# A change to a kernel

A Trainium2 kernel in raw Bass. Each change is traced through the code before it is run; then its result is given, and at the end why.

## The inputs

From the reference program:

~~~python
kernel_name = 'mk_dlrm_tower_d1_rec_r8_1bae0b'
~~~

The reference program's inputs, by name, type and shape:

~~~text
r_dense_features: float32 [512, 128]
ids: int32 [512, 26]
tbl_0: float32 [1250, 128]
tbl_1: float32 [125000, 128]
tbl_2: float32 [12500, 128]
tbl_3: float32 [1000, 128]
tbl_4: float32 [12500, 128]
tbl_5: float32 [12500, 128]
tbl_6: float32 [1000, 128]
tbl_7: float32 [1250, 128]
tbl_8: float32 [1000, 128]
tbl_9: float32 [1250, 128]
tbl_10: float32 [12500, 128]
tbl_11: float32 [1250, 128]
tbl_12: float32 [12500, 128]
tbl_13: float32 [1000, 128]
tbl_14: float32 [12500, 128]
tbl_15: float32 [12500, 128]
tbl_16: float32 [1000, 128]
tbl_17: float32 [12500, 128]
tbl_18: float32 [12500, 128]
tbl_19: float32 [1000, 128]
tbl_20: float32 [1000, 128]
tbl_21: float32 [1000, 128]
tbl_22: float32 [1000, 128]
tbl_23: float32 [1000, 128]
tbl_24: float32 [1000, 128]
tbl_25: float32 [1000, 128]
W_top1: float32 [607, 512]
b_top1: float32 [512]
W_top2: float32 [512, 256]
b_top2: float32 [256]
W_top3: float32 [256, 1]
~~~

## The kernel

This version passes the check below.

~~~python
import numpy as np
import concourse.bass as bass
from concourse import mybir
from contextlib import ExitStack
F32 = mybir.dt.float32
F32R = mybir.dt.float32r
I32 = mybir.dt.int32
I16 = mybir.dt.int16
ALU = mybir.AluOpType
ACT = mybir.ActivationFunctionType
B, D, NT = 512, 128, 26
ROWS = [1250, 125000, 12500, 1000, 12500, 12500, 1000, 1250, 1000, 1250, 12500, 1250, 12500, 1000,
        12500, 12500, 1000, 12500, 12500, 1000, 1000, 1000, 1000, 1000, 1000, 1000]
N_ONEHOT = 12
PAIRS = N_ONEHOT // 2
SMALL = [f for f in range(NT) if ROWS[f] == 1000]
ONEHOT = SMALL[len(SMALL) - N_ONEHOT:]
GATHERED = [f for f in range(NT) if f not in ONEHOT]
NG = len(GATHERED)
F = NT + 1
SLOTS = [0] + [f + 1 for f in GATHERED + ONEHOT]
TILES = B // 128
LAST = TILES - 1
CHUNK = 4
CHUNKS = [(c, min(c + CHUNK, NG + 1)) for c in range(1, NG + 1, CHUNK)]
NC_T = len(CHUNKS)
R = 8
GRP = 32
HALF = GRP // 2
PIECES = 4
PJ = HALF // PIECES
PAD = 5
NPAIR = F // 2
ZROWS = F + NPAIR
ZI = 9
ZC = F // ZI
ZK = ZI * NPAIR
H1, H2 = 512, 256
N1, N2 = H1 // 128, H2 // 128
COST = {"single": 0.46, "onehot": 0.92, "chunk": 0.5, "gram": 0.5, "dense": 0.5, "fold": 0.4, "top1": 1.36,
        "top2": 0.9, "top3": 0.5}
START, PAIR, FIRST_GATHER, GATHER = 8.5, 7.4, 7.5, 1.3
def schedule():
    steps, done = [], {}
    now = START
    def landed(q):
        tile, c = divmod(q, NC_T)
        return FIRST_GATHER + GATHER * (tile * NG + CHUNKS[c][1] - 1)
    def ready(step):
        kind, t = step[0], step[1]
        if kind == "chunk":
            return landed(t)
        if kind == "gram":
            flips = [done["chunk", q] + 0.9 for q in range(NC_T * t, NC_T * (t + 1))]
            free = done["gram", t - 1, step[2], PIECES - 1] + 0.8 if t else 0
            return max(flips + [free, done["onehot", PAIRS - 1, R - 1] + 2.6])
        if kind == "dense":
            return done["top2", t - 1, step[2]] + 0.8 if 0 < t < LAST else done["onehot", PAIRS - 1, R - 1] + 2.6
        if kind == "fold":
            return done["gram", t, 1, PIECES - 1] + 3.9
        if kind == "top1":
            return done["fold", t] + 0.9
        if kind == "top2":
            return done["top1", t, 1] + 1.0
        if kind == "top3":
            return done["top2", t, 1] + 0.7
    def run(step):
        nonlocal now
        steps.append(step)
        now += COST[step[0]]
        done[step] = now
    chunks = list(range(NC_T * TILES))
    for p in range(PAIRS):
        for step in [("single", i, j) for i in range(2) for j in range(R)] if p == 0 else [("onehot", p, j) for j in range(R)]:
            if chunks and len(chunks) > NC_T * (TILES - 2) and landed(chunks[0]) + 0.5 <= now:
                run(("chunk", chunks.pop(0)))
            if p:
                now = max(now, START + PAIR * p + 0.9 * step[2])
            run(step)
    mlps = [[("dense", t, 0), ("dense", t, 1), ("fold", t), ("top1", t, 0), ("top1", t, 1), ("top2", t, 0), ("top2", t, 1),
             ("top3", t)] for t in range(TILES)]
    order = [s[0] for s in mlps[0]]
    grams = [("gram", t, h, k) for t in range(TILES) for h in range(2) for k in range(PIECES)]
    def may(step):
        kind, t = step[0], step[1]
        if kind == "chunk":
            return not any(g[1] < t // NC_T - 1 for g in grams)
        if kind == "gram":
            return (all(("chunk", q) in done for q in range(NC_T * (t + 1)))
                    and (t < 1 or ("fold", t - 1) in done or step[2:] != (1, PIECES - 1)))
        if kind == "dense":
            return t == 0 or t == LAST and ("gram", t, 1, PIECES - 1) in done or ("top2", t - 1, 1) in done
        if kind == "fold":
            return ("gram", t, 1, PIECES - 1) in done and (t == 0 or ("top1", t - 1, 1) in done)
        if kind == "top1":
            return ("fold", t) in done and ("dense", t, 1) in done and (t == 0 or ("top2", t - 1, 1) in done)
        if kind == "top2":
            return ("top1", t, 1) in done and (t == 0 or ("top3", t - 1) in done)
        return ("top2", t, 1) in done
    while chunks or grams or any(mlps):
        heads = ([("chunk", chunks[0])] if chunks else []) + grams[:1] + [m[0] for m in mlps if m]
        heads = [s for s in heads if may(s)]
        soon = min(max(now, ready(s)) for s in heads)
        step = next(s for s in heads if max(now, ready(s)) <= soon)
        now = max(now, ready(step))
        run(step)
        if step[0] == "chunk":
            chunks.pop(0)
        elif step[0] == "gram":
            grams.pop(0)
        else:
            mlps[step[1]].pop(0)
    return steps
STEPS = schedule()
FLIPS = {step: n + 1 for n, step in enumerate(x for x in STEPS if x[0] == "chunk")}
XG_RING = 6
OH_RING = 8
IDS_RING = 3
WARM_UP = 8
def build(nc, tables, onehot_tables, gather_ids, onehot_ids, dense, w1z, w1d, w2, w3, b1, b2, out):
    with ExitStack() as ctx:
        def sb(name, shape, dt=F32):
            return ctx.enter_context(nc.sbuf_tensor(name, shape, dt))
        def bank(name):
            return ctx.enter_context(nc.psum_tensor(name, [128, 512], F32))
        def sem(name):
            return ctx.enter_context(nc.semaphore(name))
        xT = sb("xT", [128, TILES, 128 * F + PAD])
        tab = sb("tab", [128, 2, 2, R, D])
        tab_ids = sb("tab_ids", [128, IDS_RING, 2 * B], I16)
        th = sb("th", [128, 2, 2, R, D], F32R)
        tl = sb("tl", [128, 2, 2, R, D], F32R)
        oh = sb("oh", [128, OH_RING, 2 * B], F32R)
        xg = sb("xg", [128, XG_RING, CHUNK, D])
        dnT = sb("dnT", [D, B])
        gids = sb("gids", [128, TILES * NG], I32)
        gram_sb = sb("gram_sb", [128, F, GRP])
        zfull = sb("zfull", [128, ZROWS, GRP])
        z = sb("z", [128, ZC * ZK])
        zT = sb("zT", [ZK, ZC, 128])
        w1z_sb = sb("w1z_sb", [ZK, ZC, H1])
        w1d_sb = sb("w1d_sb", [128, 2, H1])
        w2_sb = sb("w2_sb", [128, N1, H2])
        small = sb("small", [128, N2 + N1 + N2])
        w3_sb, b1_sb, b2_sb = small[:, 0:N2], small[:, N2:N2 + N1], small[:, N2 + N1:]
        h1 = sb("h1", [128, N1, 128])
        h2 = sb("h2", [128, N2, 128])
        ident = sb("ident", [128, 128])
        rowno = sb("rowno", [128, R])
        y = sb("y", [1, B])
        acc = [bank(f"acc{i}") for i in range(4)]
        flip = [bank(f"flip{i}") for i in range(2)]
        prod = [bank(f"prod{i}") for i in range(2)]
        fold, last = acc[2], acc[3]
        def hid(t):
            return flip if t == LAST else acc[0:2]
        gids_in, dense_in, w1_in, w2_in, small_in = map(sem, ("gids_in", "dense_in", "w1_in", "w2_in", "small_in"))
        first_in, second_in, first_ids_in = [sem(f"first_in{i}") for i in range(2)], sem("second_in"), sem("first_ids_in")
        tab_in = [sem(f"tab_in{i}") for i in range(2)]
        ids_in = [sem(f"ids_in{i}") for i in range(IDS_RING)]
        xg_in = [sem(f"xg_in{i}") for i in range(XG_RING)]
        ident_zero, ident_ready, rowno_ready = sem("ident_zero"), sem("ident_ready"), sem("rowno_ready")
        th_ready, tl_ready, oh_ready = sem("th_ready"), sem("tl_ready"), sem("oh_ready")
        oh_used, oh_out = sem("oh_used"), sem("oh_out")
        flipped, flip_out = sem("flipped"), sem("flip_out")
        prod_done, prod_out_act, prod_out_dve = sem("prod_done"), sem("prod_out_act"), sem("prod_out_dve")
        pad_ready, turned, z_ready, folded, zT_ready = map(sem, ("pad_ready", "turned", "z_ready", "folded", "zT_ready"))
        wd_ready, dense_ready = sem("wd_ready"), sem("dense_ready")
        top1_done, h1_act, h1_dve = sem("top1_done"), sem("h1_act"), sem("h1_dve")
        top2_done, h2_act, h2_dve = sem("top2_done"), sem("h2_act"), sem("h2_dve")
        top3_done, y_ready, y_out = sem("top3_done"), sem("y_ready"), sem("y_out")
        def gathers_through(q):
            return sum(CHUNKS[k % NC_T][1] - CHUNKS[k % NC_T][0] for k in range(q % XG_RING, q + 1, XG_RING))
        def features(t):
            return xT[:, t, 0:128 * F].rearrange("p (b f) -> p b f", f=F)
        def feature(slot):
            return xT[:, :, 0:128 * F].rearrange("p t (b f) -> p t b f", f=F)[:, :, :, slot]
        def products_out(copy, h):
            return copy(gram_sb[:, :, HALF * h:HALF * h + HALF],
                        prod[h][:, 0:HALF * F].rearrange("p (j f) -> p f j", f=F))
        block = ctx.enter_context(nc.Block())
        @block.sync
        def _(sp):
            sp.dma_start(gids[:, :], gather_ids).then_inc(gids_in, 16)
            for half in range(2):
                rows = slice(R // 2 * half, R // 2 * (half + 1))
                sp.dma_start(tab[:, 0, 0, rows, :], onehot_tables[0][:, rows, :]).then_inc(first_in[half], 16)
            sp.dma_start(tab[:, 0, 1, :, :], onehot_tables[1]).then_inc(second_in, 16)
            for p in range(1, PAIRS):
                if p >= IDS_RING:
                    sp.wait_ge(oh_ready, R * (p - IDS_RING + 1))
                sp.dma_start(tab_ids[:, p % IDS_RING, :],
                             onehot_ids[p:p + 1, :].to_broadcast((128, 2 * B))).then_inc(ids_in[p % IDS_RING], 16)
                if p >= 2:
                    sp.wait_ge(tl_ready, 5 + 2 * (p - 2))
                for i in range(2):
                    sp.dma_start(tab[:, p % 2, i, :, :], onehot_tables[2 * p + i]).then_inc(tab_in[p % 2], 16)
                if p == 2:
                    sp.dma_start(dnT[:, :], dense).then_inc(dense_in, 16)
            sp.dma_start(w1d_sb[:, :, :], w1d).then_inc(w1_in, 16)
            sp.dma_start(w1z_sb[:, :, :], w1z).then_inc(w1_in, 16)
            sp.dma_start(w2_sb[:, :, :], w2).then_inc(w2_in, 16)
            sp.dma_start(w3_sb, w3).then_inc(small_in, 16)
            sp.dma_start(b1_sb, b1).then_inc(small_in, 16)
            sp.dma_start(b2_sb, b2).then_inc(small_in, 16)
            sp.wait_ge(y_ready, TILES)
            sp.dma_start(out, y[:, :]).then_inc(y_out, 16)
            sp.wait_ge(y_out, 16)
        @block.gpsimd
        def _(pool):
            nc.gpsimd.iota(rowno[:, :], [[1, R]], base=0, channel_multiplier=R,
                           allow_small_or_imprecise_dtypes=True).then_inc(rowno_ready, 1)
            nc.gpsimd.memset(ident[:, :], 0.0).then_inc(ident_zero, 1)
            pool.wait_ge(ident_zero, 1)
            nc.gpsimd.affine_select(out=ident[:, :], in_=ident[:, :], compare_op=ALU.not_equal, fill=1.0, base=0,
                                    pattern=[[-1, 128]], channel_multiplier=1).then_inc(ident_ready, 1)
            pool.wait_ge(gids_in, 16)
            for q in range(TILES * NC_T):
                t, (lo, hi) = q // NC_T, CHUNKS[q % NC_T]
                if q >= XG_RING:
                    pool.wait_ge(flipped, FLIPS["chunk", q - XG_RING])
                for s in range(lo, hi):
                    n = t * NG + s - 1
                    pool.indirect_dma_start(xg[:, q % XG_RING, s - lo, :], None, tables[s - 1],
                                            bass.IndirectOffsetOnAxis(ap=gids[:, n:n + 1], axis=0)
                                            ).then_inc(xg_in[q % XG_RING], 16)
        @block.scalar
        def _(act):
            def tables_hi(p):
                act.wait_ge(tab_in[p % 2], 32 * ((p + 1) // 2))
                if p >= 2:
                    act.wait_ge(oh_used, R * (p - 1))
                for i in range(2):
                    nc.scalar.copy(th[:, p % 2, i, :, :], tab[:, p % 2, i, :, :]).then_inc(th_ready, 1)
            act.dma_start(tab_ids[:, 0, :], onehot_ids[0:1, :].to_broadcast((128, 2 * B))).then_inc(first_ids_in, 16)
            for part in range(4):
                rows = slice(R // 4 * part, R // 4 * (part + 1))
                act.wait_ge(first_in[part // 2], 16)
                nc.scalar.copy(th[:, 0, 0, rows, :], tab[:, 0, 0, rows, :]).then_inc(th_ready, 1)
            act.wait_ge(second_in, 16)
            nc.scalar.copy(th[:, 0, 1, :, :], tab[:, 0, 1, :, :]).then_inc(th_ready, 1)
            for step in STEPS:
                kind, t = step[0], step[1]
                if kind in ("single", "onehot"):
                    p, j = (0 if kind == "single" else t), step[2]
                    if j == 0 and (kind == "onehot" or t == 1) and p + 1 < PAIRS:
                        tables_hi(p + 1)
                    if j == R - 1 and (kind == "onehot" or t == 1):
                        act.wait_ge(oh_used, R * (p + 1))
                        for i in range(2):
                            nc.scalar.copy(feature(NG + 1 + 2 * p + i),
                                           acc[2 * (p % 2) + i][:, :].rearrange("p (t b) -> p t b", b=128)).then_inc(oh_out, 1)
                elif kind == "chunk":
                    tile, (lo, hi) = t // NC_T, CHUNKS[t % NC_T]
                    act.wait_ge(flipped, FLIPS[step])
                    nc.scalar.copy(features(tile)[:, :, lo:hi],
                                   flip[FLIPS[step] % 2][:, 0:128 * (hi - lo)].rearrange("p (f b) -> p b f", b=128)
                                   ).then_inc(flip_out, 1)
                elif kind == "gram" and step[2:] == (0, PIECES - 1):
                    act.wait_ge(prod_done, 2 * t + 1)
                    if t:
                        act.wait_ge(turned, t)
                    products_out(nc.scalar.copy, 0).then_inc(prod_out_act, 1)
                elif kind == "top1" and step[2] == 0:
                    if t == 0:
                        act.wait_ge(small_in, 48)
                    act.wait_ge(top1_done, 2 * t + 1)
                    for n in range(2):
                        nc.scalar.activation(h1[:, n, :], hid(t)[0][:, 128 * n:128 * n + 128], ACT.Relu,
                                             bias=b1_sb[:, n:n + 1]).then_inc(h1_act, 1)
                elif kind == "top2" and step[2] == 0:
                    act.wait_ge(top2_done, N2 * t + 1)
                    nc.scalar.activation(h2[:, 0, :], hid(t)[0][:, 0:128], ACT.Relu, bias=b2_sb[:, 0:1]
                                         ).then_inc(h2_act, 1)
                elif kind == "top3":
                    act.wait_ge(top3_done, t + 1)
                    nc.scalar.copy(y[:, 128 * t:128 * t + 128], last[0:1, 0:128]).then_inc(y_ready, 1)
        @block.vector
        def _(dve):
            def table_lo(p, i, part):
                nc.vector.tensor_tensor(tl[:, p % 2, i, part, :], tab[:, p % 2, i, part, :],
                                        th[:, p % 2, i, part, :].bitcast(F32), ALU.subtract).then_inc(tl_ready, 1)
            def onehot_columns(p, j):
                n = R * p + j
                if n >= OH_RING:
                    dve.wait_ge(oh_used, n - OH_RING + 1)
                nc.vector.tensor_scalar(oh[:, n % OH_RING, :], tab_ids[:, p % IDS_RING, :], rowno[:, j:j + 1],
                                        None, ALU.is_equal).then_inc(oh_ready, 1)
            nc.vector.memset(xT[:, :, 128 * F:], 0.0).then_inc(pad_ready, 1)
            dve.wait_ge(rowno_ready, 1)
            dve.wait_ge(first_ids_in, 16)
            for part in range(4):
                for j in range(R // 4 * part, R // 4 * (part + 1)):
                    onehot_columns(0, j)
                dve.wait_ge(th_ready, part + 1)
                table_lo(0, 0, slice(R // 4 * part, R // 4 * (part + 1)))
            dve.wait_ge(th_ready, 5)
            table_lo(0, 1, slice(0, R))
            for p in range(1, PAIRS):
                if p >= 2:
                    dve.wait_ge(oh_used, R * (p - 1))
                for i in range(2):
                    dve.wait_ge(th_ready, 5 + 2 * (p - 1) + i + 1)
                    table_lo(p, i, slice(0, R))
                dve.wait_ge(ids_in[p % IDS_RING], 16 * (p // IDS_RING + (p % IDS_RING > 0)))
                for j in range(R):
                    onehot_columns(p, j)
            dve.wait_ge(dense_in, 16)
            nc.vector.tensor_copy(feature(0), dnT[:, :].rearrange("p (t b) -> p t b", b=128)).then_inc(dense_ready, 1)
            dve.wait_ge(w1_in, 32)
            nc.vector.tensor_tensor(w1d_sb[:, 0, :], w1d_sb[:, 0, :], w1d_sb[:, 1, :], ALU.add).then_inc(wd_ready, 1)
            for step in STEPS:
                kind, t = step[0], step[1]
                if kind == "gram" and step[2:] == (1, PIECES - 1):
                    dve.wait_ge(prod_done, 2 * t + 2)
                    products_out(nc.vector.tensor_copy, 1).then_inc(prod_out_dve, 1)
                    dve.wait_ge(prod_out_act, t + 1)
                    dve.wait_ge(prod_out_dve, t + 1)
                    nc.vector.transpose(zfull[:, 0:F, :], gram_sb[:, :, :])
                    nc.vector.transpose(zfull[:, F:ZROWS, :], gram_sb[:, 0:NPAIR, :]).then_inc(turned, 1)
                    dve.wait_ge(turned, t + 1)
                    if t:
                        dve.wait_ge(folded, t)
                    pairs = bass.AP(zfull, GRP, [[ZROWS * GRP, 128], [(GRP + 1) * ZI, ZC], [GRP, NPAIR], [GRP + 1, ZI]])
                    nc.vector.tensor_copy(z[:, :].rearrange("p (c k i) -> p c k i", c=ZC, i=ZI), pairs
                                          ).then_inc(z_ready, 1)
                elif kind == "fold":
                    dve.wait_ge(folded, t + 1)
                    nc.vector.tensor_copy(zT[:, :, :].rearrange("p c b -> p (c b)"), fold[0:ZK, 0:128 * ZC]
                                          ).then_inc(zT_ready, 1)
                elif kind == "top1" and step[2] == 1:
                    if t == 0:
                        dve.wait_ge(small_in, 48)
                    dve.wait_ge(top1_done, 2 * t + 2)
                    for n in range(2, N1):
                        nc.vector.tensor_scalar(h1[:, n, :], hid(t)[1][:, 128 * (n - 2):128 * (n - 1)], b1_sb[:, n:n + 1],
                                                0.0, ALU.add, ALU.max).then_inc(h1_dve, 1)
                elif kind == "top2" and step[2] == 1:
                    dve.wait_ge(top2_done, N2 * t + 2)
                    nc.vector.tensor_scalar(h2[:, 1, :], hid(t)[1][:, 0:128], b2_sb[:, 1:2], 0.0,
                                            ALU.add, ALU.max).then_inc(h2_dve, 1)
        @block.tensor
        def _(pe):
            def onehot_matmuls(p, i, j):
                n = R * p + j
                out_i = acc[2 * (p % 2) + i][:, :]
                one = oh[:, n % OH_RING, B * i:B * i + B]
                nc.tensor.matmul(out_i, th[:, p % 2, i, j, :], one, start=(j == 0), stop=False)
                return nc.tensor.matmul(out_i, tl[:, p % 2, i, j, :], one, start=False, stop=(j == R - 1))
            pe.wait_ge(ident_ready, 1)
            for _ in range(WARM_UP):
                nc.tensor.matmul(prod[0][:, 0:128], ident[:, :], ident[:, :], start=True, stop=True)
            for step in STEPS:
                kind, t = step[0], step[1]
                if kind == "single":
                    j = step[2]
                    pe.wait_ge(tl_ready, 5 if t else j // (R // 4) + 1)
                    if t == 0:
                        pe.wait_ge(oh_ready, j + 1)
                    done = onehot_matmuls(0, t, j)
                    if t == 1:
                        done.then_inc(oh_used, 1)
                elif kind == "onehot":
                    j = step[2]
                    if j == 0:
                        pe.wait_ge(tl_ready, 5 + 2 * t)
                        if t >= 2:
                            pe.wait_ge(oh_out, 2 * (t - 1))
                    pe.wait_ge(oh_ready, R * t + j + 1)
                    onehot_matmuls(t, 0, j)
                    onehot_matmuls(t, 1, j).then_inc(oh_used, 1)
                elif kind == "chunk":
                    tile, (lo, hi) = t // NC_T, CHUNKS[t % NC_T]
                    pe.wait_ge(xg_in[t % XG_RING], 16 * gathers_through(t))
                    if FLIPS[step] > 2:
                        pe.wait_ge(flip_out, FLIPS[step] - 2)
                    for s in range(lo, hi):
                        done = nc.tensor.transpose(flip[FLIPS[step] % 2][:, 128 * (s - lo):128 * (s - lo) + 128],
                                                   xg[:, t % XG_RING, s - lo, :], ident[:, :])
                    done.then_inc(flipped, 1)
                elif kind == "gram":
                    h, k = step[2:]
                    if h == 0 and k == 0:
                        pe.wait_ge(flip_out, FLIPS["chunk", NC_T * (t + 1) - 1])
                        if t == 0:
                            pe.wait_ge(oh_out, N_ONEHOT)
                            pe.wait_ge(dense_ready, 1)
                            pe.wait_ge(pad_ready, 1)
                    if t and k == 0:
                        pe.wait_ge(prod_out_dve if h else prod_out_act, t)
                    for j in range(PJ * k, PJ * k + PJ):
                        for s in range(4):
                            f0 = F * (GRP * s + HALF * h + j)
                            done = nc.tensor.matmul(prod[h][GRP * s:GRP * s + GRP, F * j:F * j + F],
                                                    xT[:, t, f0:f0 + GRP], xT[:, t, f0:f0 + F], start=True, stop=True)
                    if k == PIECES - 1:
                        done.then_inc(prod_done, 1)
                elif kind == "dense":
                    i = step[2]
                    if t == 0:
                        pe.wait_ge(oh_out, N_ONEHOT)
                        pe.wait_ge(w1_in, 32)
                        pe.wait_ge(wd_ready, 1)
                    elif t == LAST:
                        pe.wait_ge(flip_out, len(FLIPS))
                    else:
                        pe.wait_ge(h2_dve if i else h2_act, t)
                    for n in range(2):
                        nc.tensor.matmul(hid(t)[i][:, 128 * n:128 * n + 128],
                                         w1d_sb[:, 0, 128 * (2 * i + n):128 * (2 * i + n) + 128],
                                         dnT[:, 128 * t:128 * t + 128], start=(n == 0), stop=False, skip_group_check=True)
                elif kind == "fold":
                    if t == 0:
                        pe.wait_ge(oh_out, N_ONEHOT)
                    else:
                        pe.wait_ge(zT_ready, t)
                    pe.wait_ge(z_ready, t + 1)
                    for c in range(ZC):
                        done = nc.tensor.transpose(fold[0:ZK, 128 * c:128 * c + 128], z[:, ZK * c:ZK * c + ZK], ident[:, :])
                    done.then_inc(folded, 1)
                elif kind == "top1":
                    i = step[2]
                    if i == 0:
                        pe.wait_ge(zT_ready, t + 1)
                    for n in range(2):
                        for c in range(ZC):
                            done = nc.tensor.matmul(hid(t)[i][:, 128 * n:128 * n + 128],
                                                    w1z_sb[:, c, 128 * (2 * i + n):128 * (2 * i + n) + 128], zT[:, c, :],
                                                    start=False, stop=(c == ZC - 1), skip_group_check=True)
                    done.then_inc(top1_done, 1)
                elif kind == "top2":
                    m = step[2]
                    if t == 0:
                        pe.wait_ge(w2_in, 16)
                    for n in range(N1):
                        if m == 0 and n % 2 == 0:
                            pe.wait_ge(h1_dve if n else h1_act, 2 * t + 2)
                        done = nc.tensor.matmul(hid(t)[m][:, 0:128], w2_sb[:, n, 128 * m:128 * m + 128],
                                                h1[:, n, :], start=(n == 0), stop=(n == N1 - 1))
                    done.then_inc(top2_done, 1)
                elif kind == "top3":
                    if t == 0:
                        pe.wait_ge(small_in, 48)
                    else:
                        pe.wait_ge(y_ready, t)
                    pe.wait_ge(h2_act, t + 1)
                    pe.wait_ge(h2_dve, t + 1)
                    for m in range(N2):
                        done = nc.tensor.matmul(last[0:1, 0:128], w3_sb[:, m:m + 1], h2[:, m, :],
                                                start=(m == 0), stop=(m == N2 - 1))
                    done.then_inc(top3_done, 1)
def pair_rows():
    i0, i1 = np.triu_indices(F, k=1)
    row = {(a, b): D + n for n, (a, b) in enumerate(zip(i0.tolist(), i1.tolist()))}
    rows = []
    for c in range(ZC):
        for k in range(NPAIR):
            for i in range(ZI):
                a, b = SLOTS[ZI * c + i], SLOTS[(ZI * c + i + 1 + k) % F]
                rows.append(row[min(a, b), max(a, b)])
    return np.array(rows)
def kernel(**inputs):
    import concourse.bacc as _bacc
    from concourse import mybir as _mybir
    from concourse.bass_utils import run_bass_kernel_spmd as _run
    a = {n: np.asarray(v) for n, v in inputs.items()}
    ids = np.ascontiguousarray(a["ids"]).reshape(TILES, 128, NT)
    dense = a["r_dense_features"].T
    one = np.zeros((N_ONEHOT, 128 * R, D), np.float32)
    for i, f in enumerate(ONEHOT):
        one[i, :ROWS[f]] = a[f"tbl_{f}"]
    W1 = a["W_top1"]
    w1z = W1[pair_rows()]
    arrays = {f"table_{f}": a[f"tbl_{f}"] for f in GATHERED}
    arrays["onehot_tables"] = one.reshape(N_ONEHOT, 128, R, D)
    arrays["gather_ids"] = ids[:, :, GATHERED].transpose(1, 0, 2).reshape(128, TILES * NG)
    arrays["onehot_ids"] = ids.view(np.int16).reshape(B, NT, 2)[:, ONEHOT, 0].T.reshape(PAIRS, 2 * B)
    arrays["dense"] = dense
    arrays["w1z"] = w1z.reshape(ZC, ZK, H1).transpose(1, 0, 2)
    arrays["w1d"] = np.stack([W1[:D], W1[-D:]], axis=1)
    arrays["w2"] = a["W_top2"].reshape(N1, 128, H2).transpose(1, 0, 2)
    arrays["w3"] = a["W_top3"].reshape(N2, 128).T
    arrays["b1"] = a["b_top1"].reshape(N1, 128).T
    arrays["b2"] = a["b_top2"].reshape(N2, 128).T
    arrays = {n: np.ascontiguousarray(v) for n, v in arrays.items()}
    nc = _bacc.Bacc("TRN2", target_bir_lowering=False, num_devices=1)
    ap = {n: nc.dram_tensor(n, v.shape, _mybir.dt.from_np(v.dtype), kind="ExternalInput").ap()
          for n, v in arrays.items()}
    out = nc.dram_tensor("out", (1, B), _mybir.dt.float32, kind="ExternalOutput").ap()
    build(nc, [ap[f"table_{f}"] for f in GATHERED], *(ap[n] for n in (
        "onehot_tables", "gather_ids", "onehot_ids", "dense", "w1z", "w1d", "w2", "w3", "b1", "b2")), out)
    r = _run(nc, [arrays], core_ids=[0])
    return r.results[0]["out"].reshape(B, 1)
~~~

## The check

Each version is built for the chip and then run in the instruction-level simulator with its race detector on. The run must end, and the outputs must be finite and agree with the reference within bounds. A version can fail by a data race, a semaphore race, a deadlock, NaN or inf, wrong values, a read of memory that it has not written, or a refusal by the build. The simulator fills memory that was never written with NaN and refuses most reads of bytes that still belong to an earlier tile. The race detector takes semaphore waits and drains, with what follows from them, as order. Queue order serves between TensorE's matmuls and transposes, except in the row-tile case below; on another engine it does not order a compute instruction's write after an earlier compute instruction's read, whatever the distance. It also counts as data races, when nothing orders them, two engines on one PSUM bank and 32-partition quadrant, reads included; two matmuls from different row tiles of one tiling mode into one bank and quadrant; and two Pool instructions in which different Q7 cores both read or both write the same 16 partitions, the cores being counted from each operand's start partition. A wait on an engine's compute instruction covers its earlier compute instructions. Most reads of SBUF or PSUM bytes last written under another tensor's name are refused, padding included.

## Change 1, to the kernel above

~~~diff
--- before.py
+++ after.py
@@ -11,10 +11,15 @@
 B, D, NT = 512, 128, 26
 ROWS = [1250, 125000, 12500, 1000, 12500, 12500, 1000, 1250, 1000, 1250, 12500, 1250, 12500, 1000,
         12500, 12500, 1000, 12500, 12500, 1000, 1000, 1000, 1000, 1000, 1000, 1000]
-N_ONEHOT = 12
+SMALL = [f for f in range(NT) if ROWS[f] == 1000]
+MEDIUM = [f for f in range(NT) if ROWS[f] == 1250]
+ONEHOT = SMALL + MEDIUM[2:]
+N_ONEHOT = len(ONEHOT)
 PAIRS = N_ONEHOT // 2
-SMALL = [f for f in range(NT) if ROWS[f] == 1000]
-ONEHOT = SMALL[len(SMALL) - N_ONEHOT:]
+RP = [-(-max(ROWS[f] for f in ONEHOT[2 * p:2 * p + 2]) // 128) for p in range(PAIRS)]
+R, RMAX = RP[0], max(RP)
+JOFF = [sum(RP[:p]) for p in range(PAIRS + 1)]
+DOFF = [sum(r - 1 for r in RP[1:p]) + (RP[0] if p else 0) for p in range(PAIRS + 1)]
 GATHERED = [f for f in range(NT) if f not in ONEHOT]
 NG = len(GATHERED)
 F = NT + 1
@@ -24,7 +29,6 @@
 CHUNK = 4
 CHUNKS = [(c, min(c + CHUNK, NG + 1)) for c in range(1, NG + 1, CHUNK)]
 NC_T = len(CHUNKS)
-R = 8
 GRP = 32
 HALF = GRP // 2
 PIECES = 4
@@ -39,7 +43,7 @@
 N1, N2 = H1 // 128, H2 // 128
 COST = {"single": 0.46, "onehot": 0.92, "chunk": 0.5, "gram": 0.5, "dense": 0.5, "fold": 0.4, "top1": 1.36,
         "top2": 0.9, "top3": 0.5}
-START, PAIR, FIRST_GATHER, GATHER = 8.5, 7.4, 7.5, 1.3
+START, ROW, FIRST_GATHER, GATHER = 8.5, 0.96, 7.5, 1.35
 def schedule():
     steps, done = [], {}
     now = START
@@ -53,9 +57,9 @@
         if kind == "gram":
             flips = [done["chunk", q] + 0.9 for q in range(NC_T * t, NC_T * (t + 1))]
             free = done["gram", t - 1, step[2], PIECES - 1] + 0.8 if t else 0
-            return max(flips + [free, done["onehot", PAIRS - 1, R - 1] + 2.6])
+            return max(flips + [free, done["onehot", PAIRS - 1, RP[-1] - 1] + 1.6])
         if kind == "dense":
-            return done["top2", t - 1, step[2]] + 0.8 if 0 < t < LAST else done["onehot", PAIRS - 1, R - 1] + 2.6
+            return done["top2", t - 1, step[2]] + 0.8 if 0 < t < LAST else done["onehot", PAIRS - 1, RP[-1] - 1] + 1.6
         if kind == "fold":
             return done["gram", t, 1, PIECES - 1] + 3.9
         if kind == "top1":
@@ -71,11 +75,11 @@
         done[step] = now
     chunks = list(range(NC_T * TILES))
     for p in range(PAIRS):
-        for step in [("single", i, j) for i in range(2) for j in range(R)] if p == 0 else [("onehot", p, j) for j in range(R)]:
+        for step in [("single", i, j) for i in range(2) for j in range(R)] if p == 0 else [("onehot", p, j) for j in range(RP[p])]:
             if chunks and len(chunks) > NC_T * (TILES - 2) and landed(chunks[0]) + 0.5 <= now:
                 run(("chunk", chunks.pop(0)))
             if p:
-                now = max(now, START + PAIR * p + 0.9 * step[2])
+                now = max(now, START + ROW * (JOFF[p] + step[2]))
             run(step)
     mlps = [[("dense", t, 0), ("dense", t, 1), ("fold", t), ("top1", t, 0), ("top1", t, 1), ("top2", t, 0), ("top2", t, 1),
              ("top3", t)] for t in range(TILES)]
@@ -113,8 +117,8 @@
     return steps
 STEPS = schedule()
 FLIPS = {step: n + 1 for n, step in enumerate(x for x in STEPS if x[0] == "chunk")}
-XG_RING = 6
-OH_RING = 8
+XG_RING = 5
+OH_RING = 7
 IDS_RING = 3
 WARM_UP = 8
 def build(nc, tables, onehot_tables, gather_ids, onehot_ids, dense, w1z, w1d, w2, w3, b1, b2, out):
@@ -126,10 +130,10 @@
         def sem(name):
             return ctx.enter_context(nc.semaphore(name))
         xT = sb("xT", [128, TILES, 128 * F + PAD])
-        tab = sb("tab", [128, 2, 2, R, D])
+        tab = sb("tab", [128, 2, 2, RMAX, D])
         tab_ids = sb("tab_ids", [128, IDS_RING, 2 * B], I16)
-        th = sb("th", [128, 2, 2, R, D], F32R)
-        tl = sb("tl", [128, 2, 2, R, D], F32R)
+        th = sb("th", [128, 2, 2, RMAX, D], F32R)
+        tl = sb("tl", [128, 2, 2, RMAX, D], F32R)
         oh = sb("oh", [128, OH_RING, 2 * B], F32R)
         xg = sb("xg", [128, XG_RING, CHUNK, D])
         dnT = sb("dnT", [D, B])
@@ -146,9 +150,11 @@
         h1 = sb("h1", [128, N1, 128])
         h2 = sb("h2", [128, N2, 128])
         ident = sb("ident", [128, 128])
-        rowno = sb("rowno", [128, R])
+        rowno = sb("rowno", [128, R + RMAX])
+        rowneg = sb("rowneg", [128, 2])
         y = sb("y", [1, B])
-        acc = [bank(f"acc{i}") for i in range(4)]
+        wide = [ctx.enter_context(nc.psum_tensor(f"wide{i}", [128, 1024], F32)) for i in range(2)]
+        acc = [wide[i // 2][:, 512 * (i % 2):512 * (i % 2) + 512] for i in range(4)]
         flip = [bank(f"flip{i}") for i in range(2)]
         prod = [bank(f"prod{i}") for i in range(2)]
         fold, last = acc[2], acc[3]
@@ -161,6 +167,7 @@
         xg_in = [sem(f"xg_in{i}") for i in range(XG_RING)]
         ident_zero, ident_ready, rowno_ready = sem("ident_zero"), sem("ident_ready"), sem("rowno_ready")
         th_ready, tl_ready, oh_ready = sem("th_ready"), sem("tl_ready"), sem("oh_ready")
+        rowneg_ready, distance, oh_act = sem("rowneg_ready"), sem("distance"), sem("oh_act")
         oh_used, oh_out = sem("oh_used"), sem("oh_out")
         flipped, flip_out = sem("flipped"), sem("flip_out")
         prod_done, prod_out_act, prod_out_dve = sem("prod_done"), sem("prod_out_act"), sem("prod_out_dve")
@@ -173,8 +180,11 @@
             return sum(CHUNKS[k % NC_T][1] - CHUNKS[k % NC_T][0] for k in range(q % XG_RING, q + 1, XG_RING))
         def features(t):
             return xT[:, t, 0:128 * F].rearrange("p (b f) -> p b f", f=F)
-        def feature(slot):
-            return xT[:, :, 0:128 * F].rearrange("p t (b f) -> p t b f", f=F)[:, :, :, slot]
+        def feature(lo, hi):
+            return xT[:, :, 0:128 * F].rearrange("p t (b f) -> p t b f", f=F)[:, :, :, lo:hi]
+        def rows_of(p, j):
+            k = j if RP[p] == R else R + j
+            return rowno[:, k:k + 1]
         def products_out(copy, h):
             return copy(gram_sb[:, :, HALF * h:HALF * h + HALF],
                         prod[h][:, 0:HALF * F].rearrange("p (j f) -> p f j", f=F))
@@ -185,16 +195,18 @@
             for half in range(2):
                 rows = slice(R // 2 * half, R // 2 * (half + 1))
                 sp.dma_start(tab[:, 0, 0, rows, :], onehot_tables[0][:, rows, :]).then_inc(first_in[half], 16)
-            sp.dma_start(tab[:, 0, 1, :, :], onehot_tables[1]).then_inc(second_in, 16)
+            sp.dma_start(tab[:, 0, 1, 0:R, :], onehot_tables[1]).then_inc(second_in, 16)
             for p in range(1, PAIRS):
                 if p >= IDS_RING:
-                    sp.wait_ge(oh_ready, R * (p - IDS_RING + 1))
+                    sp.wait_ge(oh_ready, DOFF[p - IDS_RING + 1])
+                    if p > IDS_RING:
+                        sp.wait_ge(oh_act, p - IDS_RING)
                 sp.dma_start(tab_ids[:, p % IDS_RING, :],
                              onehot_ids[p:p + 1, :].to_broadcast((128, 2 * B))).then_inc(ids_in[p % IDS_RING], 16)
                 if p >= 2:
                     sp.wait_ge(tl_ready, 5 + 2 * (p - 2))
                 for i in range(2):
-                    sp.dma_start(tab[:, p % 2, i, :, :], onehot_tables[2 * p + i]).then_inc(tab_in[p % 2], 16)
+                    sp.dma_start(tab[:, p % 2, i, 0:RP[p], :], onehot_tables[2 * p + i]).then_inc(tab_in[p % 2], 16)
                 if p == 2:
                     sp.dma_start(dnT[:, :], dense).then_inc(dense_in, 16)
             sp.dma_start(w1d_sb[:, :, :], w1d).then_inc(w1_in, 16)
@@ -208,7 +220,9 @@
             sp.wait_ge(y_out, 16)
         @block.gpsimd
         def _(pool):
-            nc.gpsimd.iota(rowno[:, :], [[1, R]], base=0, channel_multiplier=R,
+            nc.gpsimd.iota(rowno[:, 0:R], [[1, R]], base=0, channel_multiplier=R,
+                           allow_small_or_imprecise_dtypes=True).then_inc(rowno_ready, 1)
+            nc.gpsimd.iota(rowno[:, R:], [[1, RMAX]], base=0, channel_multiplier=RMAX,
                            allow_small_or_imprecise_dtypes=True).then_inc(rowno_ready, 1)
             nc.gpsimd.memset(ident[:, :], 0.0).then_inc(ident_zero, 1)
             pool.wait_ge(ident_zero, 1)
@@ -229,27 +243,43 @@
             def tables_hi(p):
                 act.wait_ge(tab_in[p % 2], 32 * ((p + 1) // 2))
                 if p >= 2:
-                    act.wait_ge(oh_used, R * (p - 1))
+                    act.wait_ge(oh_used, JOFF[p - 1])
                 for i in range(2):
-                    nc.scalar.copy(th[:, p % 2, i, :, :], tab[:, p % 2, i, :, :]).then_inc(th_ready, 1)
+                    nc.scalar.copy(th[:, p % 2, i, 0:RP[p], :], tab[:, p % 2, i, 0:RP[p], :]).then_inc(th_ready, 1)
+            def last_onehot(p):
+                n = JOFF[p + 1] - 1
+                act.wait_ge(ids_in[p % IDS_RING], 16 * (p // IDS_RING + (p % IDS_RING > 0)))
+                if n >= OH_RING:
+                    act.wait_ge(oh_used, n - OH_RING + 1)
+                k = RP[p] != R
+                nc.scalar.activation(oh[:, n % OH_RING, :], tab_ids[:, p % IDS_RING, :], ACT.Abs,
+                                     bias=rowneg[:, k:k + 1]).then_inc(distance, 1)
+                act.wait_ge(distance, p)
+                nc.scalar.activation(oh[:, n % OH_RING, :], oh[:, n % OH_RING, :].bitcast(F32), ACT.Relu,
+                                     bias=1.0, scale=-1.0).then_inc(oh_act, 1)
             act.dma_start(tab_ids[:, 0, :], onehot_ids[0:1, :].to_broadcast((128, 2 * B))).then_inc(first_ids_in, 16)
             for part in range(4):
                 rows = slice(R // 4 * part, R // 4 * (part + 1))
                 act.wait_ge(first_in[part // 2], 16)
                 nc.scalar.copy(th[:, 0, 0, rows, :], tab[:, 0, 0, rows, :]).then_inc(th_ready, 1)
             act.wait_ge(second_in, 16)
-            nc.scalar.copy(th[:, 0, 1, :, :], tab[:, 0, 1, :, :]).then_inc(th_ready, 1)
+            nc.scalar.copy(th[:, 0, 1, 0:R, :], tab[:, 0, 1, 0:R, :]).then_inc(th_ready, 1)
+            act.wait_ge(rowno_ready, 2)
+            nc.scalar.mul(rowneg[:, 0:1], rowno[:, R - 1:R], -1.0).then_inc(rowneg_ready, 1)
+            nc.scalar.mul(rowneg[:, 1:2], rowno[:, R + RMAX - 1:R + RMAX], -1.0).then_inc(rowneg_ready, 1)
+            act.wait_ge(rowneg_ready, 2)
             for step in STEPS:
                 kind, t = step[0], step[1]
                 if kind in ("single", "onehot"):
                     p, j = (0 if kind == "single" else t), step[2]
                     if j == 0 and (kind == "onehot" or t == 1) and p + 1 < PAIRS:
                         tables_hi(p + 1)
-                    if j == R - 1 and (kind == "onehot" or t == 1):
-                        act.wait_ge(oh_used, R * (p + 1))
-                        for i in range(2):
-                            nc.scalar.copy(feature(NG + 1 + 2 * p + i),
-                                           acc[2 * (p % 2) + i][:, :].rearrange("p (t b) -> p t b", b=128)).then_inc(oh_out, 1)
+                    if j == RP[p] - 1 and (kind == "onehot" or t == 1):
+                        if p + 1 < PAIRS:
+                            last_onehot(p + 1)
+                        act.wait_ge(oh_used, JOFF[p + 1])
+                        nc.scalar.copy(feature(NG + 1 + 2 * p, NG + 3 + 2 * p),
+                                       wide[p % 2][:, :].rearrange("p (i t b) -> p t b i", i=2, b=128)).then_inc(oh_out, 1)
                 elif kind == "chunk":
                     tile, (lo, hi) = t // NC_T, CHUNKS[t % NC_T]
                     act.wait_ge(flipped, FLIPS[step])
@@ -281,13 +311,13 @@
                 nc.vector.tensor_tensor(tl[:, p % 2, i, part, :], tab[:, p % 2, i, part, :],
                                         th[:, p % 2, i, part, :].bitcast(F32), ALU.subtract).then_inc(tl_ready, 1)
             def onehot_columns(p, j):
-                n = R * p + j
+                n = JOFF[p] + j
                 if n >= OH_RING:
                     dve.wait_ge(oh_used, n - OH_RING + 1)
-                nc.vector.tensor_scalar(oh[:, n % OH_RING, :], tab_ids[:, p % IDS_RING, :], rowno[:, j:j + 1],
+                nc.vector.tensor_scalar(oh[:, n % OH_RING, :], tab_ids[:, p % IDS_RING, :], rows_of(p, j),
                                         None, ALU.is_equal).then_inc(oh_ready, 1)
             nc.vector.memset(xT[:, :, 128 * F:], 0.0).then_inc(pad_ready, 1)
-            dve.wait_ge(rowno_ready, 1)
+            dve.wait_ge(rowno_ready, 2)
             dve.wait_ge(first_ids_in, 16)
             for part in range(4):
                 for j in range(R // 4 * part, R // 4 * (part + 1)):
@@ -298,15 +328,15 @@
             table_lo(0, 1, slice(0, R))
             for p in range(1, PAIRS):
                 if p >= 2:
-                    dve.wait_ge(oh_used, R * (p - 1))
+                    dve.wait_ge(oh_used, JOFF[p - 1])
                 for i in range(2):
                     dve.wait_ge(th_ready, 5 + 2 * (p - 1) + i + 1)
-                    table_lo(p, i, slice(0, R))
+                    table_lo(p, i, slice(0, RP[p]))
                 dve.wait_ge(ids_in[p % IDS_RING], 16 * (p // IDS_RING + (p % IDS_RING > 0)))
-                for j in range(R):
+                for j in range(RP[p] - 1):
                     onehot_columns(p, j)
             dve.wait_ge(dense_in, 16)
-            nc.vector.tensor_copy(feature(0), dnT[:, :].rearrange("p (t b) -> p t b", b=128)).then_inc(dense_ready, 1)
+            nc.vector.tensor_copy(feature(0, 1), dnT[:, :].rearrange("p (t b i) -> p t b i", b=128, i=1)).then_inc(dense_ready, 1)
             dve.wait_ge(w1_in, 32)
             nc.vector.tensor_tensor(w1d_sb[:, 0, :], w1d_sb[:, 0, :], w1d_sb[:, 1, :], ALU.add).then_inc(wd_ready, 1)
             for step in STEPS:
@@ -342,11 +372,11 @@
         @block.tensor
         def _(pe):
             def onehot_matmuls(p, i, j):
-                n = R * p + j
-                out_i = acc[2 * (p % 2) + i][:, :]
+                n = JOFF[p] + j
+                out_i = acc[2 * (p % 2) + i]
                 one = oh[:, n % OH_RING, B * i:B * i + B]
                 nc.tensor.matmul(out_i, th[:, p % 2, i, j, :], one, start=(j == 0), stop=False)
-                return nc.tensor.matmul(out_i, tl[:, p % 2, i, j, :], one, start=False, stop=(j == R - 1))
+                return nc.tensor.matmul(out_i, tl[:, p % 2, i, j, :], one, start=False, stop=(j == RP[p] - 1))
             pe.wait_ge(ident_ready, 1)
             for _ in range(WARM_UP):
                 nc.tensor.matmul(prod[0][:, 0:128], ident[:, :], ident[:, :], start=True, stop=True)
@@ -365,8 +395,11 @@
                     if j == 0:
                         pe.wait_ge(tl_ready, 5 + 2 * t)
                         if t >= 2:
-                            pe.wait_ge(oh_out, 2 * (t - 1))
-                    pe.wait_ge(oh_ready, R * t + j + 1)
+                            pe.wait_ge(oh_out, t - 1)
+                    if j < RP[t] - 1:
+                        pe.wait_ge(oh_ready, DOFF[t] + j + 1)
+                    else:
+                        pe.wait_ge(oh_act, t)
                     onehot_matmuls(t, 0, j)
                     onehot_matmuls(t, 1, j).then_inc(oh_used, 1)
                 elif kind == "chunk":
@@ -383,7 +416,7 @@
                     if h == 0 and k == 0:
                         pe.wait_ge(flip_out, FLIPS["chunk", NC_T * (t + 1) - 1])
                         if t == 0:
-                            pe.wait_ge(oh_out, N_ONEHOT)
+                            pe.wait_ge(oh_out, PAIRS)
                             pe.wait_ge(dense_ready, 1)
                             pe.wait_ge(pad_ready, 1)
                     if t and k == 0:
@@ -398,7 +431,7 @@
                 elif kind == "dense":
                     i = step[2]
                     if t == 0:
-                        pe.wait_ge(oh_out, N_ONEHOT)
+                        pe.wait_ge(oh_out, PAIRS)
                         pe.wait_ge(w1_in, 32)
                         pe.wait_ge(wd_ready, 1)
                     elif t == LAST:
@@ -411,7 +444,7 @@
                                          dnT[:, 128 * t:128 * t + 128], start=(n == 0), stop=False, skip_group_check=True)
                 elif kind == "fold":
                     if t == 0:
-                        pe.wait_ge(oh_out, N_ONEHOT)
+                        pe.wait_ge(oh_out, PAIRS)
                     else:
                         pe.wait_ge(zT_ready, t)
                     pe.wait_ge(z_ready, t + 1)
@@ -466,13 +499,13 @@
     a = {n: np.asarray(v) for n, v in inputs.items()}
     ids = np.ascontiguousarray(a["ids"]).reshape(TILES, 128, NT)
     dense = a["r_dense_features"].T
-    one = np.zeros((N_ONEHOT, 128 * R, D), np.float32)
+    arrays = {f"table_{f}": a[f"tbl_{f}"] for f in GATHERED}
     for i, f in enumerate(ONEHOT):
-        one[i, :ROWS[f]] = a[f"tbl_{f}"]
+        one = np.zeros((128 * RP[i // 2], D), np.float32)
+        one[:ROWS[f]] = a[f"tbl_{f}"]
+        arrays[f"onehot_{f}"] = one.reshape(128, RP[i // 2], D)
     W1 = a["W_top1"]
     w1z = W1[pair_rows()]
-    arrays = {f"table_{f}": a[f"tbl_{f}"] for f in GATHERED}
-    arrays["onehot_tables"] = one.reshape(N_ONEHOT, 128, R, D)
     arrays["gather_ids"] = ids[:, :, GATHERED].transpose(1, 0, 2).reshape(128, TILES * NG)
     arrays["onehot_ids"] = ids.view(np.int16).reshape(B, NT, 2)[:, ONEHOT, 0].T.reshape(PAIRS, 2 * B)
     arrays["dense"] = dense
@@ -487,7 +520,7 @@
     ap = {n: nc.dram_tensor(n, v.shape, _mybir.dt.from_np(v.dtype), kind="ExternalInput").ap()
           for n, v in arrays.items()}
     out = nc.dram_tensor("out", (1, B), _mybir.dt.float32, kind="ExternalOutput").ap()
-    build(nc, [ap[f"table_{f}"] for f in GATHERED], *(ap[n] for n in (
-        "onehot_tables", "gather_ids", "onehot_ids", "dense", "w1z", "w1d", "w2", "w3", "b1", "b2")), out)
+    build(nc, [ap[f"table_{f}"] for f in GATHERED], [ap[f"onehot_{f}"] for f in ONEHOT], *(ap[n] for n in (
+        "gather_ids", "onehot_ids", "dense", "w1z", "w1d", "w2", "w3", "b1", "b2")), out)
     r = _run(nc, [arrays], core_ids=[0])
     return r.results[0]["out"].reshape(B, 1)
~~~

### Trace

**Step 1. The hunks, in order.**
- Constants: `ONEHOT = SMALL + MEDIUM[2:]`; new `RP`, `R, RMAX`, `JOFF`, `DOFF`.
- Schedule: `ROW` replaces `PAIR`, `GATHER` becomes 1.35, and loops over `RP[p]` replace loops over `R`.
- `XG_RING` goes 6 to 5 and `OH_RING` 8 to 7.
- `tab`, `th`, `tl` take `RMAX`; `rowno` grows; `rowneg` is new.
- PSUM: two `wide` tensors of two banks each, with `acc` as views of them.
- Semaphores `rowneg_ready`, `distance`, `oh_act` are new; `feature(lo, hi)` and `rows_of` are new or changed.
- SP: id-ring waits by `DOFF` and `oh_act`; table DMAs of `0:RP[p]`.
- Pool: two `iota` instructions.
- ScalarE: `last_onehot`, the `rowneg` multiplies, one wide evacuation per pair.
- VectorE: `JOFF`, `rows_of`, `RP[p] - 1` columns for p >= 1, a four-dimensional dense copy.
- TensorE: `JOFF`; waits on `oh_act`; `oh_out` counted per pair.
- Host: one padded array per one-hot table.

**Step 2. Constants by hand.** `SMALL` is 3, 6, 8, 13, 16, 19 to 25, which is 12 tables. `MEDIUM` is 0, 7, 9, 11, so 9 and 11 join. `N_ONEHOT` = 14 and `PAIRS` = 7. `RP` = 8 six times, then 10, because 1250/128 rounds up to 10. `JOFF` = 0, 8, 16, 24, 32, 40, 48, 58. `DOFF` = 0, 8, 15, 22, 29, 36, 43, 52. `NG` = 12, with chunks (1,5), (5,9), (9,13), so `NC_T` = 3. The comprehensions are at module level, so their names resolve. F stays 27, and 13 + 14 slots fill it.

**Step 3. Does SBUF still hold everything?** Bytes per partition: `xT` 55376; `tab`, `th`, `tl` 61440; `tab_ids` 6144; `oh` 28672; `xg` 10240; `dnT` 2048; `gids` 192; `gram_sb` 3456; `zfull` 5120; `z` 1404; `zT` 1536; `w1z_sb` 6144; `w1d_sb` 4096; `w2_sb` 4096; `small` 32; `h1` 2048; `h2` 1024; `ident` 512; `rowno` 72; `rowneg` 8; `y` 2048. The sum is 195708. The Trainium skill's SBUF page gives about 208 KiB usable, 212992 bytes, so there is room. PSUM uses 4 + 2 + 2 = 8 banks, exactly the bank count.

**Step 4. Does the smaller `oh` ring suit pair 0?** VectorE's `onehot_columns(0, j)` has n = j:
`if n >= OH_RING: dve.wait_ge(oh_used, n - OH_RING + 1)`.
- j = 0: n = 0, slot 0, no wait; `oh_ready` reaches 1.
- j = 3: slot 3, no wait; `oh_ready` reaches 4.
- j = 6: slot 6, no wait; `oh_ready` reaches 7.
- j = 7: n = 7, and 7 >= 7 holds, so VectorE waits for `oh_used` >= 1 before it writes slot 0.

With the old ring of 8, pair 0 never took that branch.

**Step 5. Who raises `oh_used` to 1?** The order of the steps is `("single", i, j) for i in range(2) for j in range(R)`: all eight steps with i = 0 precede any with i = 1. On TensorE, with t = i:
`done = onehot_matmuls(0, t, j)` and `if t == 1: done.then_inc(oh_used, 1)`.
The first increment therefore belongs to ("single", 1, 0), which stands in TensorE's queue after ("single", 0, 7). The only other increment, in the "onehot" branch, comes later still.

**Step 6. Can TensorE get to ("single", 1, 0)?** For t = 0 it waits on `pe.wait_ge(tl_ready, 5 if t else j // (R // 4) + 1)` and `pe.wait_ge(oh_ready, j + 1)`.
- j = 0: `tl_ready` 1, which follows part 0's columns 0 and 1. Met.
- j = 5: `tl_ready` 3, after part 2's columns 4 and 5. Met.
- j = 6: `tl_ready` 6 // 2 + 1 = 4. The fourth `table_lo` follows `for j in range(R // 4 * part, ...)` with part = 3, that is, columns 6 and 7, on VectorE's queue.

VectorE stops at column 7, before that `table_lo`. TensorE stops at ("single", 0, 6). Even past it, ("single", 0, 7) would need `oh_ready` >= 8, which is column 7's own increment. Neither wait can be met.

**Step 7. Can a chunk step or another engine break the ring?** Interleaved chunk steps increment only `flipped`. ScalarE's pair-0 copies need only `first_in` and `second_in`; later it does `tables_hi(1)` and `last_onehot(1)`. With n = 15 that waits for `oh_used` >= 9. It raises no `oh_used`. SP waits at p = 2 for `tl_ready` >= 5, which stays at 3. Pool fills its ring and then waits on `flipped`. No path reaches `oh_used`.

**Step 8. Do the id ring and the table waits hold?** The p = 4 id load overwrites pair 1 after `oh_ready` >= 15 and `oh_act` >= 1, which are exactly the readers of pair 1. The p = 6 load takes 29 and 3, which fit pair 3. For p = 3 the wait is 8, and pair 0 has no ScalarE reader. `tables_hi(p)` waits for `JOFF[p - 1]`, the end of pair p - 2, the last user of the `th` slot. These counts agree.

**Step 9. Are the new operands legal, and written before they are read?** `rowneg` reads `rowno` after `rowno_ready` >= 2, and its users follow `rowneg_ready` >= 2. `last_onehot` computes 1 - |id - row| clipped at 0, which is one only at equality for integers. Its second activation reads the first one's output after `distance` >= p, as a same-engine read needs. The wide copy reads two banks of one PSUM tensor, and `oh_used` >= `JOFF[p + 1]` precedes it. `oh_out` now rises once per pair, and `t - 1` and `PAIRS` follow that. The Trainium skill does not say whether the builder takes `bias=1.0` as written; nothing printed forbids it.

**Step 10. Weighing.** Space, banks, id ring and evacuation counts agree. The cycle of steps 4 to 6 lies at the very start and depends on no timing: VectorE's column 7 needs `oh_used` 1, and TensorE's ("single", 1, 0), which gives it, stands behind steps that need column 7. No earlier race or unwritten read turned up. The forecast is a deadlock in pair 0.

Verdict before the run: it deadlocks (chance of passing: 2 in 100).

### Result

The version deadlocked.

~~~text
DeadlockException: Deadlock detected!
simulate(): machine quiescent with 11 timeline(s) still parked — deadlock:
  Core 0: DVE waits for PE, PE waits for DVE.
  Core 0: DVE is stuck at I-424 (TensorScalarPtr, kernel.py:317): oh_used (Sem128) is 0 and must be >= 1. PE I-665 (Matmult, kernel.py:379) would add 1, but comes 7 instructions after I-656, where PE is stuck; 57 more instructions would add to it.
  Core 0: PE is stuck at I-656 (EventSemaphore, just before kernel.py:378): tl_ready (Sem123) is 3 and must be >= 4. DVE I-426 (TensorTensor, kernel.py:311) would add 1, but comes 1 instruction after I-424, where DVE is stuck; 13 more instructions would add to it.
  Core 0: SP is stuck at I-61 (DMACopy, kernel.py:209): tl_ready (Sem123) is 3 and must be >= 5. DVE I-426 (TensorTensor, kernel.py:311) would add 1, but comes 1 instruction after I-424, where DVE is stuck; 13 more instructions would add to it.
  Core 0: PL is stuck at I-168 (RegisterMove, just before kernel.py:238): flipped (Sem130) is 0 and must be >= 1. PE I-676 (Matmult, kernel.py:411) 
~~~

## Trying a fix

Steps 4 to 6 found it: VectorE's `oh_used` wait (0, must be >= 1) is column 7's, and TensorE's `tl_ready` wait (3, must be >= 4) is ("single", 0, 6). The tool's cut message confirms that cycle. `OH_RING = 7` set it off; pair 0 needs 8 slots.

~~~diff
--- before.py
+++ after.py
@@ -119,5 +119,5 @@
 FLIPS = {step: n + 1 for n, step in enumerate(x for x in STEPS if x[0] == "chunk")}
 XG_RING = 5
-OH_RING = 7
+OH_RING = 8
 IDS_RING = 3
 WARM_UP = 8
~~~

Pair 0 uses n = 0 to 7, so none of its columns waits on `oh_used`. For pair 6, `last_onehot` waits for 50, which only the pair's first two steps must supply; they need `oh_out` 5, already given. SBUF grows by 4096 bytes to 199804, under 212992. The remaining risks are a stricter allocator than that total suggests, and a fault in the new ScalarE one-hot path, which the deadlock hid. Neither appears likely. Chance of passing: 84 in 100.

The patched version passed the check.

The pass confirms that pair 0 now runs through and that the allocator takes the 4096 added bytes; it shows nothing of a chip, where the patched version was not run. The patch cures the fault without any added order. It gives up the shorter `oh` ring and nothing else of the change. Reordering pair 0's "single" steps, with `table_lo(0, 1)` moved earlier, would be a larger mend and is untested.

## Why change 1 failed

The rule comes from the code: a ring must hold every entry that has to be filled before its first release. Before the change a ring of 8 protected these same loops, because pair 0 fills eight entries and frees none until its second pass. A chip would hang too, since each wait needs an instruction behind the other in an in-order queue (not run).

The trace in hindsight. The forecast was right, by the true cause. Steps 4 to 6 decided it: the branch taken at n = 7, the first `oh_used` increment belonging to ("single", 1, 0), and `tl_ready` 4 lying behind column 7. One sentence of step 7 is too narrow, without effect on the forecast: a chunk step also raises `flip_out` on ScalarE, besides `flipped` on TensorE; neither is `oh_used`. The doubt in step 9 over `bias=1.0` is settled as far as build and simulator go, since the patched version keeps that line and passes.

To carry over. When a ring is shortened, count how many entries the producer must fill before the consumer's first release, and check whether anything the consumer needs before that release is queued behind the producer's wait.
